# A change to a kernel

A Trainium2 kernel in raw Bass for eight cores. Each change is traced through the code before it is run; then its result is given, and at the end why.

## The inputs

From the reference program:

~~~python
kernel_name = 'mk_seq_preln_d1_jaxref_1024_8058e7'
def setup_inputs(seed: int = 0):
    np.random.seed(seed)
    _w = jnp.asarray
    def _L0_attn_setup():
        import jax, jax.numpy as jnp
        import numpy as np
        import math
        HIDDEN = 1024
        HEADS = 16
        HEAD_DIM = HIDDEN // HEADS
        NUM_FEATURES = 64
        B, N = (4, 4096)
        def _feature_map(x, rf):
            proj = jnp.einsum('bhnd,fd->bhnf', x, rf) / jnp.sqrt(jnp.float32(NUM_FEATURES))
            norm = jnp.linalg.norm(x, axis=-1, keepdims=True)
            return jnp.exp(proj - norm)
        key = jax.random.key(seed)
        ks = jax.random.split(key, 5)
        x = jax.random.normal(ks[0], (B, N, HIDDEN), dtype=jnp.float32)
        w_qkv = jax.random.normal(ks[1], (3 * HIDDEN, HIDDEN), dtype=jnp.float32) / math.sqrt(HIDDEN)
        w_out = jax.random.normal(ks[2], (HIDDEN, HIDDEN), dtype=jnp.float32) / math.sqrt(HIDDEN)
        b_out = jnp.zeros((HIDDEN,), dtype=jnp.float32)
        random_features = jax.random.normal(ks[3], (NUM_FEATURES, HEAD_DIM), dtype=jnp.float32)
        return {'x': x, 'w_qkv': w_qkv, 'w_out': w_out, 'b_out': b_out, 'random_features': random_features}
    _L0_attn_in = _L0_attn_setup()
    def _L0_ffn_setup():
        import jax, jax.numpy as jnp
        import numpy as np
        HIDDEN = 1024
        INTER = 4096
        key = jax.random.key(seed)
        k1, k2, k3, k4, k5 = jax.random.split(key, 5)
        hidden_states = jax.random.normal(k1, (4, 2048, HIDDEN), dtype=jnp.float32)
        W1 = jax.random.normal(k2, (HIDDEN, INTER), dtype=jnp.float32) * (1.0 / np.sqrt(HIDDEN))
        b1 = jax.random.normal(k3, (INTER,), dtype=jnp.float32) * 0.02
        W2 = jax.random.normal(k4, (INTER, HIDDEN), dtype=jnp.float32) * (1.0 / np.sqrt(INTER))
        b2 = jax.random.normal(k5, (HIDDEN,), dtype=jnp.float32) * 0.02
        return {'hidden_states': hidden_states, 'W1': W1, 'b1': b1, 'W2': W2, 'b2': b2}
    _L0_ffn_in = _L0_ffn_setup()
    _d = {
        "L0_attn_x": _L0_attn_in["x"],
        "L0_attn_w_qkv": _L0_attn_in["w_qkv"],
        "L0_attn_w_out": _L0_attn_in["w_out"],
        "L0_attn_b_out": _L0_attn_in["b_out"],
        "L0_attn_random_features": _L0_attn_in["random_features"],
        "L0_ffn_W1": _L0_ffn_in["W1"],
        "L0_ffn_b1": _L0_ffn_in["b1"],
        "L0_ffn_W2": _L0_ffn_in["W2"],
        "L0_ffn_b2": _L0_ffn_in["b2"],
    }
    _x0 = _d["L0_attn_x"]
    _d["L0_attn_x"] = jax.random.normal(jax.random.fold_in(jax.random.key(seed), 1), (8, 2048, 1024), dtype=_x0.dtype)
    del _x0
    return _d
~~~

## The kernel

This version passes the check below. Parts that the changes do not touch are left out, as marked.

~~~python
import math
import numpy as np
from contextlib import ExitStack
import concourse.bass as bass
import concourse.mybir as mybir
from concourse.bass_utils import run_bass_kernel_spmd
F32 = mybir.dt.float32
BF16 = mybir.dt.bfloat16
AF = mybir.ActivationFunctionType
OP = mybir.AluOpType
NCORES = 8
D = 1024
T = 2048
INTER = 4096
NT = T // 128
NC = 4
def build_nc():
    nc = bass.Bass("TRN2", target_bir_lowering=False)
    x_h = nc.dram_tensor("x", [T, D], F32, kind="ExternalInput").ap()
    wq_h = nc.dram_tensor("wq", [2 * 128, 4096], F32, kind="ExternalInput").ap()
    wk_h = nc.dram_tensor("wk", [8 * 128, 1024], F32, kind="ExternalInput").ap()
    wv_h = nc.dram_tensor("wv", [2 * 128, 4096], F32, kind="ExternalInput").ap()
    wo_h = nc.dram_tensor("wo", [2 * 128, 4096], F32, kind="ExternalInput").ap()
    w1_h = nc.dram_tensor("w1", [8 * 128, 4096], F32, kind="ExternalInput").ap()
    w2_h = nc.dram_tensor("w2", [8 * 128, 4096], F32, kind="ExternalInput").ap()
    id_h = nc.dram_tensor("ident", [128, 128], F32, kind="ExternalInput").ap()
    rf2_h = nc.dram_tensor("rf2", [128, 128], F32, kind="ExternalInput").ap()
    obk_h = nc.dram_tensor("obk", [128, 128], F32, kind="ExternalInput").ap()
    nqw_h = nc.dram_tensor("nqw", [128, 64], F32, kind="ExternalInput").ap()
    exp_h = nc.dram_tensor("expf", [128, 1024], F32, kind="ExternalInput").ap()
    bout_h = nc.dram_tensor("bout", [128, 1024], F32, kind="ExternalInput").ap()
    b1_h = nc.dram_tensor("b1", [128, 32], F32, kind="ExternalInput").ap()
    b2_h = nc.dram_tensor("b2", [128, 1024], F32, kind="ExternalInput").ap()
    out_h = nc.dram_tensor("out", [T, D], F32, kind="ExternalOutput").ap()
    es = ExitStack()
    with es:
        def sbuf(n, sh, dt, stack=es):
            return stack.enter_context(nc.sbuf_tensor(n, sh, dt))
        def sem(n):
            return es.enter_context(nc.semaphore(n))
        xr = sbuf("xr", [128, NT * 1024], F32)
        uT = sbuf("uT", [128, NC * 4096], BF16)
        cst = sbuf("cst", [128, 4], F32)
        b1s = sbuf("b1_sb", [128, 32], F32)
        bias = sbuf("bias_rows", [128, 1024], F32)
        ident = sbuf("ident_bf", [128, 128], BF16)
        rf2b = sbuf("rf2_bf", [128, 128], BF16)
        obkb = sbuf("obk_bf", [128, 128], BF16)
        onec = sbuf("onec_bf", [128, 8], BF16)
        nqwb = sbuf("nqw_bf", [128, 64], BF16)
        expfb = sbuf("expf_bf", [128, 1024], BF16)
        ssb = sbuf("s_sb", [128, 8], F32)
        bnst = [sbuf(f"bnst{i}", [128, 12], F32) for i in range(2)]
        mv = sbuf("mv", [128, 2 * 32], F32)
        lnv = sbuf("lnv", [128, 32], F32)
        rstd = sbuf("rstd", [128, 32], F32)
        nkl = sbuf("nkl", [128, 64], F32)
        nk = [sbuf(f"nk{i}", [128, 64], F32) for i in range(NC)]
        ub = [sbuf(f"ub{i}", [128, 1024], BF16) for i in range(2)]
        esq = ExitStack()
        kb2 = sbuf("k2", [128, 4096], BF16, esq)
        kqa = sbuf("ksq_a", [128, 4096], BF16, esq)
        esq.close()
        wqb = sbuf("wq_bf", [128, 8192], BF16)
        esw = ExitStack()
        kb0 = sbuf("k0", [128, 4096], BF16, esw)
        kb1 = sbuf("k1", [128, 4096], BF16, esw)
        esw.close()
        wob = sbuf("wo_bf", [128, 8192], BF16)
        esx = ExitStack()
        wkb = sbuf("wk_bf", [128, 8192], BF16, esx)
        wvb = sbuf("wv_bf", [128, 8192], BF16, esx)
        esx.close()
        esx = ExitStack()
        qp = [sbuf(f"qp{i}", [128, 4096], BF16, esx) for i in range(2)]
        kvb = sbuf("KV_bf", [128, 1024], BF16, esx)
        scols = sbuf("s_cols", [128, 256], BF16, esx)
        rE = sbuf("rE", [128, 512], F32, esx)
        rL = sbuf("rL", [128, 512], F32, esx)
        rRb = sbuf("rRb", [128, 512], BF16, esx)
        ubx = [sbuf(f"ubx{i}", [128, 1024], BF16, esx) for i in range(2)]
        esx.close()
        w2c = [sbuf(f"w2_c{i}", [128, 4096], BF16) for i in range(2)]
        h_odd = sbuf("h_odd", [128, 8192], BF16)
        esy = ExitStack()
        kb3 = sbuf("k3", [128, 4096], BF16, esy)
        kqb = sbuf("ksq_b", [128, 4096], BF16, esy)
        esy.close()
        w2a = [sbuf(f"w2_a{i}", [128, 4096], BF16) for i in range(2)]
        esz = ExitStack()
        kpre = [sbuf(f"kpre{i}", [128, 1024], F32, esz) for i in range(2)]
        kp = [sbuf(f"kp{i}", [128, 1024], BF16, esz) for i in range(2)]
        vb = [sbuf(f"v{i}", [128, 1024], BF16, esz) for i in range(2)]
        esz.close()
        w1a = [sbuf(f"w1_a{i}", [128, 4096], BF16) for i in range(2)]
        ub2 = ub + ubx
# ... lines 97 to 100 left out
        W2s = [w2a, w2c]
        esp = ExitStack()
        Tb = [esp.enter_context(nc.psum_tensor(f"T{i}", [128, 1024], BF16)) for i in range(8)]
        esp.close()
        PP = [es.enter_context(nc.psum_tensor(f"P{i}", [128, 1024], F32)) for i in range(4)]
        def bank(i):
            return PP[i // 2][:, (i % 2) * 512:(i % 2 + 1) * 512]
        TBK = [2 + n % 2 for n in range(16)]
        m_x = [sem(f"x_in{g}") for g in range(NT)]
        m_id, m_rf, m_ob, m_nw, m_ex, m_b1, m_bo, m_b2 = [
            sem(n + "_in") for n in ("ident", "rf", "obk", "nqw", "expf", "b1", "bout", "b2")]
        m_wk = [sem(f"wk_in{i}") for i in range(8)]
        m_wv = [sem(f"wv_in{i}") for i in range(2)]
        m_wq = [sem(f"wq_in{i}") for i in range(2)]
        m_wo = [sem(f"wo_in{i}") for i in range(2)]
        m_w1 = [sem(f"w1_in{i}") for i in range(8)]
        m_w2 = [sem(f"w2_in{i}") for i in range(8)]
        m_tr = [sem(f"tr_in{c}") for c in range(NC)]
        m_out = sem("out_done")
        p_t, p_k, p_nk, p_v, p_p, p_kv, p_ks = [
            sem("pe_" + n) for n in ("tr", "k", "nk", "v", "projk", "kv", "ksum")]
        p_q, p_pj, p_nq, p_den, p_rb, p_m, p_wo, p_h, p_o = [
            sem("pe_" + n) for n in ("q", "projq", "nq", "den", "rb", "m", "wo", "h", "o")]
        a_lnv, a_rs, a_ut, a_k, a_nkl, a_nk, a_kp, a_v, a_kvb, a_q, a_qp, a_rl, a_re, a_rE, a_rn, a_rr, a_m, a_h = [
            sem("act_" + n) for n in ("lnv", "rstd", "uT", "k", "nkl", "nk", "kp", "v", "kvb", "q", "qp", "rl",
                                      "re", "rE", "rn", "rr", "m", "h")]
        a_warm = sem("act_table")
        d_id = sem("dve_ident")
        d_init, d_bn, d_mv, d_u, d_sk, d_kpre, d_ss, d_kz, d_kvb, d_sc, d_sq, d_rD, d_qs, d_m, d_x, d_o = [
            sem("dve_" + n) for n in ("init", "bn", "mv", "u", "sqk", "kpre", "ksum", "kvzero", "kvb", "scols",
                                      "sqq", "rD", "qs", "m", "x", "o")]
        d_b1, d_b2 = sem("dve_bout"), sem("dve_b2")
        N_INIT = 4
        def xt(g):
            return xr[:, g * 1024:(g + 1) * 1024]
        def sp_prog(s):
            def xload(g):
                s.dma_start(out=xt(g), in_=x_h[g * 128:(g + 1) * 128, :]).then_inc(m_x[g], 16)
            for g in range(4):
                xload(g)
            s.wait_ge(m_wk[0], 16)
            for g in range(4, 8):
                xload(g)
            s.wait_ge(m_wk[6], 16)
            for g in range(8, 16):
                xload(g)
            s.wait_ge(d_id, 1)
            s.dma_start(out=bias[:], in_=bout_h).then_inc(m_bo, 16)
            s.dma_start(out=b1s[:], in_=b1_h).then_inc(m_b1, 16)
            s.wait_ge(d_b1, 16)
            s.dma_start(out=bias[:], in_=b2_h).then_inc(m_b2, 16)
            for g in range(NT):
                c = g // 4
                if g % 4 == 0:
                    s.wait_ge(p_q, c * 8 + 8)
                s.wait_ge(d_u, 16 + g + 1)
                s.dma_start(out=uT[:, c * 4096:(c + 1) * 4096].rearrange("p (d t) -> p d t", d=8)
                            [:, :, (g % 4) * 128:(g % 4 + 1) * 128], in_=ub2[g % 4][:],
                            transpose=True).then_inc(m_tr[c], 16)
            for n in range(15):
                s.wait_ge(d_o, 48 + n + 1)
                s.dma_start(out=out_h[n * 128:(n + 1) * 128, :], in_=xt(n)).then_inc(m_out, 16)
            for r in range(2):
                s.wait_ge(d_o, 64 + r)
                s.dma_start(out=out_h[15 * 128:16 * 128, r * 512:(r + 1) * 512],
                            in_=xr[:, 15 * 1024 + r * 512:15 * 1024 + (r + 1) * 512]).then_inc(m_out, 16)
            s.wait_ge(m_out, 17 * 16)
        def pool_prog(g):
            def load(out, in_, s):
                g.dma_start(out=out, in_=in_).then_inc(s, 16)
# ... lines 171 to 179 left out
            load(nqwb[:], nqw_h, m_nw)
            g.wait_ge(p_nk, 3)
            load(wqb[:, 4096:8192], wq_h[128:256, :], m_wq[1])
            g.wait_ge(p_p, 8)
            for i in range(2):
                load(wob[:, i * 4096:(i + 1) * 4096], wo_h[i * 128:(i + 1) * 128, :], m_wo[i])
            g.wait_ge(p_p, 12)
            load(wqb[:, 0:4096], wq_h[0:128, :], m_wq[0])
            def w1(i, dst):
                load(dst, w1_h[i * 128:(i + 1) * 128, :], m_w1[i])
            def w2(i, dst):
                load(dst, w2_h[i * 128:(i + 1) * 128, :], m_w2[i])
            g.wait_ge(p_ks, 16)
            for i in range(2):
                w1(i, W1s[0][i][:])
            g.wait_ge(p_pj, 32)
            g.wait_ge(p_nq, 4)
            for i in range(2):
                w2(i, W2s[0][i][:])
            g.wait_ge(p_wo, 16)
            g.wait_ge(m_tr[3], 64)
            for i in range(2):
                w1(2 + i, W1s[1][i])
                w2(2 + i, W2s[1][i][:])
            for gp in range(2, 4):
                g.wait_ge(p_h, (gp - 1) * 16)
                for i in range(2):
                    w1(2 * gp + i, W1s[gp % 2][i][:] if gp % 2 == 0 else W1s[1][i])
                g.wait_ge(p_o, (gp - 1) * 16)
                for i in range(2):
                    w2(2 * gp + i, W2s[gp % 2][i][:])
        def pe_prog(t):
            free = {}
            def take(*banks):
                for b in banks:
                    for s, v in free.get(b, ()):
                        t.wait_ge(s, v)
            def tr(n):
                b = TBK[n]
                take(b)
                t.wait_ge(d_u, n + 1)
                for dc in range(8):
                    ins = t.transpose(Tb[b][:, dc * 128:(dc + 1) * 128], ub[n % 2][:, dc * 128:(dc + 1) * 128],
                                      ident[:])
                ins.then_inc(p_t, 1)
                free[b] = [(a_ut, n + 1)]
            def kgroup(c, j):
                b = j % 2
                take(b)
                if c == 0:
                    t.wait_ge(m_wk[j], 16)
                if j == 0:
                    t.wait_ge(a_ut, 4 * c + 4)
                for dc in range(8):
                    ins = t.matmul(bank(b), wkb[:, (j * 8 + dc) * 128:(j * 8 + dc + 1) * 128],
                                   uT[:, c * 4096 + dc * 512:c * 4096 + (dc + 1) * 512], start=dc == 0, stop=dc == 7)
                ins.then_inc(p_k, 1)
                free[b] = [(a_k, c * 8 + j + 1)]
            def nkprod(c, b):
                take(b)
                if c == 0:
                    t.wait_ge(m_ob, 16)
                t.wait_ge(d_sk, c * 8 + 8)
                for s4 in range(4):
                    for j in range(8):
                        ins = t.matmul(bank(b)[:, s4 * 16:(s4 + 1) * 16],
                                       kq[c % 2][:, j * 512 + s4 * 128:j * 512 + (s4 + 1) * 128],
                                       obkb[:, 16 * j:16 * (j + 1)], start=j == 0, stop=j == 7)
                ins.then_inc(p_nk, 1)
                free[b] = [(a_nkl, c + 1)]
            def vprod(g):
                c, s4 = g // 4, g % 4
                for r in range(2):
                    b = 4 + r
                    take(b)
                    for dc in range(8):
                        if g == 0 and r == 0 and dc % 4 == 0:
                            t.wait_ge(m_wv[dc // 4], 16)
                        ins = t.matmul(bank(b), uT[:, c * 4096 + dc * 512 + s4 * 128:
                                                   c * 4096 + dc * 512 + (s4 + 1) * 128],
                                       wvb[:, dc * 1024 + r * 512:dc * 1024 + (r + 1) * 512],
                                       start=dc == 0, stop=dc == 7)
                    ins.then_inc(p_v, 1)
                    free[b] = [(a_v, 2 * g + r + 1)]
            def projk(g):
                c, s4 = g // 4, g % 4
                take(2, 3)
                if g == 0:
                    t.wait_ge(m_rf, 16)
                t.wait_ge(a_k, c * 8 + 8)
                for p in range(8):
                    ins = t.matmul(PP[1][:, p * 128:(p + 1) * 128],
                                   kb[c][:, p * 512 + s4 * 128:p * 512 + (s4 + 1) * 128], rf2b[:],
                                   start=True, stop=True)
                ins.then_inc(p_p, 1)
                free[2] = free[3] = [(d_kpre, g + 1)]
            def kvks(g, b):
                t.wait_ge(a_kp, g + 1)
                t.wait_ge(a_v, 2 * g + 2)
                for p in range(8):
                    ins = t.matmul(PP[3][:, p * 128:(p + 1) * 128], vb[g % 2][:, p * 128:(p + 1) * 128],
                                   kp[g % 2][:, p * 128:(p + 1) * 128],
                                   start=g == 0 and p % 4 == 0, stop=g == NT - 1, skip_group_check=True)
                ins.then_inc(p_kv, 1)
                take(b)
                for p in range(8):
                    ins = t.matmul(bank(b)[:, p:p + 1], kp[g % 2][:, p * 128:(p + 1) * 128], onec[:, 0:1],
                                   start=True, stop=True)
                ins.then_inc(p_ks, 1)
                free[b] = [(d_ss, g + 1)]
            def kstage(c):
                for j in range(8):
                    kgroup(c, j)
                    if c >= 1 and j == 1:
                        nkprod(c - 1, 4)
                    if c == 0 and j in (2, 4, 6, 7):
                        tr(4 + (2, 4, 6, 7).index(j))
                    elif 0 < c < 3 and j % 2 == 0:
                        tr(4 * (c + 1) + j // 2)
            def sstage(c):
                for s4 in range(4):
                    g = 4 * c + s4
                    vprod(g)
                    if g == 0:
                        nkprod(3, 0)
                    projk(g)
                    if g > 0:
                        kvks(g - 1, 1)
            def projq(c, p):
                b = 2 + p % 2
                take(b)
                t.wait_ge(a_q, c * 8 + p + 1)
                t.matmul(bank(b), rf2b[:], q_c[:, p * 512:(p + 1) * 512], start=True, stop=True).then_inc(p_pj, 1)
                free[b] = [(a_qp, c * 8 + p + 1)]
            def nqprod(c):
                take(2)
                if c == 0:
                    t.wait_ge(m_nw, 16)
                t.wait_ge(d_sq, c * 8 + 8)
                for a in range(2):
                    for i in range(4):
                        p = 2 * i + a
                        ins = t.matmul(bank(2)[32 * i:32 * (i + 1), :], nqwb[:, 32 * a:32 * (a + 1)],
                                       sqq[:, p * 512:(p + 1) * 512], start=a == 0, stop=a == 1,
                                       tile_position=(0, 32 * i))
                ins.then_inc(p_nq, 1)
                free[2] = [(a_rl, c + 1)]
            def den(c):
                take(3)
                t.wait_ge(a_qp, c * 8 + 8)
                if c == 0:
                    t.wait_ge(d_sc, 4)
                for a in range(2):
                    for i in range(4):
                        p = 2 * i + a
                        ins = t.matmul(bank(3)[32 * i:32 * (i + 1), :], scols[:, 32 * p:32 * (p + 1)],
                                       qp[c % 2][:, p * 512:(p + 1) * 512], start=a == 0, stop=a == 1,
                                       tile_position=(0, 32 * i))
                ins.then_inc(p_den, 1)
                free[3] = [(d_rD, c + 1)]
            def rb(c, p):
                b = 4 + p % 2
                take(b)
                if p == 0:
                    if c == 0:
                        t.wait_ge(m_ex, 16)
                    t.wait_ge(a_rr, c + 1)
                t.matmul(bank(b), expfb[:, p * 128:(p + 1) * 128], rRb[:], start=True, stop=True).then_inc(p_rb, 1)
                free[b] = [(d_qs, c * 8 + p + 1)]
            def mprod(p):
                take(6, 7)
                if p == 0:
                    t.wait_ge(a_kvb, 1)
                    t.wait_ge(d_kvb, 1)
                if p % 4 == 0:
                    t.wait_ge(m_wo[p // 4], 16)
                for r in range(2):
                    ins = t.matmul(bank(6 + r), kvb[:, p * 128:(p + 1) * 128],
                                   wob[:, p * 1024 + r * 512:p * 1024 + (r + 1) * 512], start=True, stop=True)
                ins.then_inc(p_m, 1)
                free[6] = free[7] = [(a_m, p + 1), (d_m, p + 1)]
            def wo(g, lo):
                c, s4 = g // 4, g % 4
                take(lo, lo + 1)
                if s4 == 0:
                    t.wait_ge(d_qs, c * 8 + 8)
                    if c == 0:
                        t.wait_ge(a_m, 8)
                        t.wait_ge(d_m, 8)
                for p in range(8):
                    for r in range(2):
                        ins = t.matmul(bank(lo + r), qp[c % 2][:, p * 512 + s4 * 128:p * 512 + (s4 + 1) * 128],
                                       wob[:, p * 1024 + r * 512:p * 1024 + (r + 1) * 512], start=p == 0, stop=p == 7)
                ins.then_inc(p_wo, 1)
                free[lo] = free[lo + 1] = [(d_x, g + 1)]
            def qstage(c):
                for j in range(8):
                    b = j % 2
                    take(b)
                    if c == 0 and j % 4 == 0:
                        t.wait_ge(m_wq[j // 4], 16)
                    for dc in range(8):
                        ins = t.matmul(bank(b), wqb[:, (j * 8 + dc) * 128:(j * 8 + dc + 1) * 128],
                                       uT[:, c * 4096 + dc * 512:c * 4096 + (dc + 1) * 512],
                                       start=dc == 0, stop=dc == 7)
                    ins.then_inc(p_q, 1)
                    free[b] = [(a_q, c * 8 + j + 1)]
                    if j > 0:
                        projq(c, j - 1)
                    if c == 0:
                        if j == 0:
                            kvks(NT - 1, 4)
                            free[6] = free[7] = [(a_kvb, 1), (d_kvb, 1)]
                        if j >= 3:
                            mprod(j - 3)
                    elif c == 1:
                        if j == 0:
                            den(0)
                        if j < 3:
                            mprod(5 + j)
                        if j >= 4:
                            rb(0, 2 * (j - 4))
                            rb(0, 2 * (j - 4) + 1)
                    else:
                        if 3 <= j <= 6:
                            rb(c - 1, 2 * (j - 3))
                            rb(c - 1, 2 * (j - 3) + 1)
                if c < 2:
                    projq(c, 7)
                    nqprod(c)
            def wostage(c):
                for s4 in range(4):
                    wo(4 * c + s4, 4 + 2 * (s4 % 2))
                    if s4 == 0 and c > 0:
                        projq(c + 1, 7)
                        nqprod(c + 1)
                    if s4 == 1:
                        den(c + 1)
            def ffn1(gp, th, ic):
# ... lines 419 to 426 left out
                for dc in range(8):
                    for r in range(2):
                        ch = 2 * th + r
                        ins = t.matmul(bank(lo + r), w[:, (ic % 4) * 1024 + dc * 128:(ic % 4) * 1024 + (dc + 1) * 128],
                                       uT[:, ch * 4096 + dc * 512:ch * 4096 + (dc + 1) * 512],
                                       start=dc == 0, stop=dc == 7)
                ins.then_inc(p_h, 1)
                free[lo] = free[lo + 1] = [(a_h, (gp * 2 + th) * 8 + ic + 1)]
            def ffn2(gp, th, s8):
# ... lines 436 to 445 left out
                for r, i in order:
# ... lines 447 to 451 left out
                    if last and i == 7:
                        ins.then_inc(p_o, 1)
                if not last:
                    ins.then_inc(p_o, 1)
                free[lo] = free[lo + 1] = [(d_o, blk * 8 + s8 + 1)]
            t.wait_ge(d_id, 1)
            for n in range(4):
                tr(n)
            t.wait_ge(d_init, N_INIT)
            for c in range(NC):
                kstage(c)
# ... lines 463 to 482 left out
        def act_prog(s):
            def ln(n):
                s.wait_ge(d_mv, n + 1)
                s.activation(out=lnv[:, n:n + 1], in_=mv[:, 2 * n + 1:2 * n + 2], func=AF.Ln,
                             bias=cst[:, 0:1]).then_inc(a_lnv, 1)
                s.wait_ge(a_lnv, n + 1)
                s.activation(out=rstd[:, n:n + 1], in_=lnv[:, n:n + 1], func=AF.Exp, scale=-0.5).then_inc(a_rs, 1)
            def ut(n):
                c, s4 = n // 4, n % 4
                s.wait_ge(p_t, n + 1)
                s.copy(out=uT[:, c * 4096:(c + 1) * 4096].rearrange("p (d t) -> p d t", d=8)[:, :, s4 * 128:
                                                                                              (s4 + 1) * 128],
                       in_=Tb[TBK[n]].ap().rearrange("p (d t) -> p d t", d=8)).then_inc(a_ut, 1)
            def kcopy(c, j):
                s.wait_ge(p_k, c * 8 + j + 1)
                s.copy(out=kb[c][:, j * 512:(j + 1) * 512], in_=bank(j % 2)).then_inc(a_k, 1)
            def nkrows(c):
                s.wait_ge(p_nk, c + 1)
                if c > 0:
                    s.wait_ge(a_nk, c)
                s.activation(out=nkl[:], in_=bank(4 if c < 3 else 0)[:, 0:64], func=AF.Ln).then_inc(a_nkl, 1)
                s.wait_ge(a_nkl, c + 1)
                s.activation(out=nk[c][:], in_=nkl[:], func=AF.Exp, scale=0.5).then_inc(a_nk, 1)
            def kstage(c):
                n0 = 4 * (c + 1)
                for j in range(8):
                    if 0 < c < 3 and j == 0:
                        ln(n0 + 1)
                    kcopy(c, j)
                    if c == 0:
                        if j in (0, 2, 4):
                            ln(n0 + j // 2)
                        if j in (2, 4, 6):
                            ut(n0 + j // 2 - 1)
                        if j == 7:
                            ln(n0 + 3)
                            ut(n0 + 3)
                            ln(n0 + 4)
                        continue
                    if j == 1:
                        nkrows(c - 1)
                    if c < 3:
                        if j == 0:
                            ut(n0)
                        elif j == 2:
                            ln(n0 + 2)
                            ut(n0 + 1)
                        elif j == 4:
                            ln(n0 + 3)
                            ut(n0 + 2)
                        elif j == 6:
                            if c < 2:
                                ln(n0 + 4)
                            ut(n0 + 3)
            def sstage(c):
                for s4 in range(4):
                    g = 4 * c + s4
                    for r in range(2):
                        s.wait_ge(p_v, 2 * g + r + 1)
                        if g >= 2:
                            s.wait_ge(p_kv, g - 1)
                        s.copy(out=vb[g % 2][:, r * 512:(r + 1) * 512], in_=bank(4 + r)).then_inc(a_v, 1)
                    if g == 0:
                        nkrows(3)
                    s.wait_ge(d_kpre, g + 1)
                    if g >= 2:
                        s.wait_ge(p_ks, g - 1)
                    s.activation(out=kp[g % 2][:], in_=kpre[g % 2][:], func=AF.Exp).then_inc(a_kp, 1)
            def qcopy(c, j):
                s.wait_ge(p_q, c * 8 + j + 1)
                s.copy(out=q_c[:, j * 512:(j + 1) * 512], in_=bank(j % 2)).then_inc(a_q, 1)
            def qexp(c, p):
                s.wait_ge(p_pj, c * 8 + p + 1)
                s.activation(out=qp[c % 2][:, p * 512:(p + 1) * 512], in_=bank(2 + p % 2), func=AF.Exp,
                             scale=0.125).then_inc(a_qp, 1)
            def mcopy(p):
                s.wait_ge(p_m, p + 1)
                s.copy(out=wob[:, p * 1024:p * 1024 + 512], in_=bank(6)).then_inc(a_m, 1)
            def rows(c):
                s.wait_ge(p_nq, c + 1)
                if c > 0:
                    s.wait_ge(a_rn, c)
                s.activation(out=rE[:], in_=bank(2), func=AF.Ln).then_inc(a_rl, 1)
                s.wait_ge(a_rl, c + 1)
                s.activation(out=rL[:], in_=rE[:], func=AF.Exp, scale=0.5).then_inc(a_re, 1)
                s.wait_ge(a_re, c + 1)
                s.activation(out=rE[:], in_=rL[:], func=AF.Exp, bias=cst[:, 1:2]).then_inc(a_rE, 1)
            def recip(c):
                s.wait_ge(d_rD, c + 1)
                s.activation(out=rL[:], in_=rE[:], func=AF.Ln).then_inc(a_rn, 1)
                s.wait_ge(a_rn, c + 1)
                if c > 0:
                    s.wait_ge(p_rb, 8 * c)
                s.activation(out=rRb[:], in_=rL[:], func=AF.Exp, scale=-1.0).then_inc(a_rr, 1)
            def qstage(c):
                for j in range(8):
                    qcopy(c, j)
                    if c == 0 and j == 0:
                        s.wait_ge(p_kv, NT)
                        s.wait_ge(d_kz, 2)
                        s.copy(out=kvb[0:64, :].rearrange("p (a f) -> p a f", a=8)[:, :, 0:64],
                               in_=PP[3][0:64, :].rearrange("p (a f) -> p a f", a=8)[:, :, 0:64]).then_inc(a_kvb, 1)
                    if c == 1 and j == 0:
                        rows(0)
                    if c >= 2 and j == 0:
                        ln(16 + 4 * (c - 2) + 3)
                    if j > 0:
                        qexp(c, j - 1)
                    if c == 0 and j >= 3:
                        mcopy(j - 3)
                    if c == 1 and j < 3:
                        mcopy(5 + j)
                    if c == 1 and j == 1:
                        recip(0)
                if c < 2:
                    qexp(c, 7)
            def wostage(c):
                n0 = 16 + 4 * c
                if c > 0:
                    qexp(c + 1, 7)
                rows(c + 1)
                ln(n0)
                ln(n0 + 1)
                recip(c + 1)
                ln(n0 + 2)
            def hidden(gp, th, ic):
                blk = 2 * gp + th
                s.wait_ge(p_h, blk * 8 + ic + 1)
                if blk >= 2 and ic == 0:
                    s.wait_ge(p_o, (blk - 1) * 8)
                i = 8 * gp + ic
                s.activation(out=h[blk % 2][:, ic * 1024:(ic + 1) * 1024], in_=PP[(ic + 1) % 2][:], func=AF.Relu,
                             bias=b1s[:, i:i + 1]).then_inc(a_h, 1)
            s.dma_start(out=bias[:, 0:128], in_=id_h).then_inc(m_id, 16)
            s.wait_ge(d_init, N_INIT)
            s.activation(out=lnv[:, 31:32], in_=cst[:, 0:1], func=AF.Ln).then_inc(a_warm, 1)
            ln(0)
# ... lines 620 to 652 left out
        def dve_prog(v):
            def stats(n):
                x = xt(n % 16)
                if n < 16:
                    v.wait_ge(m_x[n], 16)
                else:
                    v.wait_ge(d_x, n - 16 + 1)
                if n >= 2:
                    v.wait_ge(d_mv, n - 1)
                for r in range(2):
                    v.bn_stats(bnst[n % 2][:, 6 * r:6 * (r + 1)], x[:, r * 512:(r + 1) * 512]).then_inc(d_bn, 1)
                v.wait_ge(d_bn, 2 * n + 2)
                v.bn_aggr(mv[:, 2 * n:2 * n + 2], bnst[n % 2].ap().rearrange("p (a b) -> p a b", a=2)
                          ).then_inc(d_mv, 1)
            def norm(n):
                v.wait_ge(a_rs, n + 1)
                if n >= 20:
                    if n % 4 == 0:
                        v.wait_ge(m_tr[(n - 20) // 4], 64)
                elif 2 <= n < 18:
                    v.wait_ge(p_t, n - 1)
                u = ub[n % 2] if n < 16 else ub2[n % 4]
                v.tensor_scalar(out=u[:], in0=xt(n % 16), scalar1=mv[:, 2 * n:2 * n + 1],
                                scalar2=rstd[:, n:n + 1], op0=OP.subtract, op1=OP.mult).then_inc(d_u, 1)
            def sqk(c, j):
                v.wait_ge(a_k, c * 8 + j + 1)
                src = kb[c][:, j * 512:(j + 1) * 512]
                v.tensor_mul(kq[c % 2][:, j * 512:(j + 1) * 512], src, src).then_inc(d_sk, 1)
            def ksum(g, b):
                v.wait_ge(p_ks, g + 1)
                if g > 0:
                    v.wait_ge(d_ss, g)
                v.tensor_add(ssb[:], ssb[:], bank(b)[:, 0:8]).then_inc(d_ss, 1)
            def kstage(c):
                n0 = 4 * (c + 1)
                for j in range(8):
                    if c == 0:
                        sqk(0, j)
                        if j in (0, 2, 4, 6):
                            stats(n0 + j // 2)
                            norm(n0 + j // 2)
                        if j == 7:
                            stats(n0 + 4)
                            norm(n0 + 4)
                    else:
                        if c < 3 and j in (0, 2, 4):
                            stats(n0 + j // 2 + 1)
                        if c < 2 and j == 6:
                            stats(n0 + 4)
                        sqk(c, j)
                        if c < 3 and j in (0, 2, 4):
                            norm(n0 + j // 2 + 1)
                        if c < 2 and j == 6:
                            norm(n0 + 4)
            def sstage(c):
                for s4 in range(4):
                    g = 4 * c + s4
                    v.wait_ge(p_p, g + 1)
                    v.wait_ge(a_nk, c + 1)
                    if g >= 2:
                        v.wait_ge(a_kp, g - 1)
                    v.scalar_tensor_tensor(
                        out=kpre[g % 2].ap().rearrange("p (a f) -> p a f", a=16),
                        in0=PP[1].ap().rearrange("p (a f) -> p a f", a=16), scalar=0.125,
                        in1=nk[c][:, s4 * 16:(s4 + 1) * 16][:, :, None].broadcast_to([128, 16, 64]),
                        op0=OP.mult, op1=OP.subtract).then_inc(d_kpre, 1)
                    if g > 0:
                        ksum(g - 1, 1)
                    if g == 0:
                        v.wait_ge(m_bo, 16)
                    v.tensor_add(xt(g), xt(g), bias[:]).then_inc(d_b1, 1)
            def sqq_(c, j):
                v.wait_ge(a_q, c * 8 + j + 1)
                src = q_c[:, j * 512:(j + 1) * 512]
                v.tensor_mul(sqq[:, j * 512:(j + 1) * 512], src, src).then_inc(d_sq, 1)
            def mcopy(p):
                v.wait_ge(p_m, p + 1)
                v.tensor_copy(wob[:, p * 1024 + 512:(p + 1) * 1024], bank(7)).then_inc(d_m, 1)
            def denom(c):
                v.wait_ge(p_den, c + 1)
                v.wait_ge(a_rE, c + 1)
                v.tensor_add(rE[:], rE[:], bank(3)).then_inc(d_rD, 1)
            def qscale(c, p):
                v.wait_ge(p_rb, c * 8 + p + 1)
                f = qp[c % 2][:, p * 512:(p + 1) * 512]
                v.tensor_mul(f, bank(4 + p % 2), f).then_inc(d_qs, 1)
            def resid(g, lo):
                v.wait_ge(p_wo, g + 1)
                v.wait_ge(d_b1, g + 1)
                v.tensor_add(xt(g), xt(g), PP[lo // 2][:]).then_inc(d_x, 1)
            def qstage(c):
                if c == 0:
                    v.wait_ge(p_v, 2 * NT)
                    v.memset(kvb[:], 0.0).then_inc(d_kz, 1)
                    v.memset(scols[:], 0.0).then_inc(d_kz, 1)
                for j in range(8):
                    sqq_(c, j)
                    if c == 0:
                        if j == 0:
                            v.wait_ge(p_kv, NT)
                            v.wait_ge(d_kz, 2)
                            v.tensor_copy(kvb[64:128, :].rearrange("p (a f) -> p a f", a=8)[:, :, 64:128],
                                          PP[3][64:128, :].rearrange("p (a f) -> p a f", a=8)[:, :, 64:128]
                                          ).then_inc(d_kvb, 1)
                            ksum(NT - 1, 4)
                            v.wait_ge(d_ss, NT)
                            sc_v = scols.ap().rearrange("p (i a r h) -> p i a r h", i=4, a=2, r=8)
                            for a in range(2):
                                for u in range(2):
                                    lo = 64 * u
                                    src = ssb[lo:lo + 64, :].rearrange("p (i a) -> p i a", a=2)[:, :, a:a + 1]
                                    v.tensor_copy(sc_v[lo:lo + 64, :, a, :, 2 * a + u],
                                                  src.broadcast_to([64, 4, 8])).then_inc(d_sc, 1)
                        if j >= 3:
                            mcopy(j - 3)
                    elif c == 1:
                        if j == 0:
                            denom(0)
                        if j < 3:
                            mcopy(5 + j)
                        if j >= 4:
                            qscale(0, 2 * (j - 4))
                            qscale(0, 2 * (j - 4) + 1)
                    else:
                        if j < 2:
                            norm(16 + 4 * (c - 2) + 2 + j)
                        if 3 <= j <= 6:
                            qscale(c - 1, 2 * (j - 3))
                            qscale(c - 1, 2 * (j - 3) + 1)
# ... lines 782 to 794 left out
            def accum(blk, s8):
                g = (blk % 2) * 8 + s8
                lo = 6 if s8 % 2 == 0 else 4
                if blk < 2:
                    v.wait_ge(d_x, g + 1)
                elif blk < 4:
                    v.wait_ge(d_b2, g + 1)
                else:
                    v.wait_ge(d_o, (blk - 2) * 8 + s8 + 1)
                if blk == 7 and s8 == 7:
                    for r in range(2):
                        v.wait_ge(p_o, blk * 8 + s8 + 1 + r)
                        x = xr[:, g * 1024 + r * 512:g * 1024 + (r + 1) * 512]
                        v.tensor_add(x, x, bank(lo + r)).then_inc(d_o, 1)
                else:
                    v.wait_ge(p_o, blk * 8 + s8 + 1)
                    v.tensor_add(xt(g), xt(g), PP[lo // 2][:]).then_inc(d_o, 1)
            v.memset(cst[:, 0:1], 1e-5).then_inc(d_init, 1)
            v.memset(cst[:, 1:2], math.log(1e-6)).then_inc(d_init, 1)
            v.memset(onec[:], 1.0).then_inc(d_init, 1)
            v.memset(ssb[:], 0.0).then_inc(d_init, 1)
            stats(0)
            v.wait_ge(m_id, 16)
            v.tensor_copy(ident[:], bias[:, 0:128]).then_inc(d_id, 1)
            stats(1)
            norm(0)
            stats(2)
            norm(1)
            stats(3)
            norm(2)
            norm(3)
            v.wait_ge(d_init, N_INIT)
            for c in range(NC):
                kstage(c)
# ... lines 829 to 850 left out
            for blk in range(8):
                if blk == 2:
                    v.wait_ge(m_b2, 16)
                    for g in range(NT):
                        v.wait_ge(d_o, g + 1)
                        v.tensor_add(xt(g), xt(g), bias[:]).then_inc(d_b2, 1)
                for s8 in range(8):
# ... lines 858 to 876 left out
    def blocks(w):
        return np.ascontiguousarray(w.reshape(8, 128, 8, 128).transpose(3, 0, 2, 1).reshape(128, 8192))
# ... lines 879 to 903 left out
    def pieces(w, n):
        return np.ascontiguousarray(w.reshape(128, n, -1).transpose(1, 0, 2).reshape(n * 128, -1))
# ... lines 906 to 920 left out
~~~

## The check

Each version is built for the chip and then run in the instruction-level simulator with its race detector on. The run must end, and the outputs must be finite and agree with the reference within bounds. A version can fail by a data race, a semaphore race, a deadlock, NaN or inf, wrong values, a read of memory that it has not written, or a refusal by the build. The simulator fills memory that was never written with NaN and refuses most reads of bytes that still belong to an earlier tile.

## Change 1, to the kernel above

~~~diff
--- before.py
+++ after.py
@@ -46,10 +46,9 @@
         ident = sbuf("ident_bf", [128, 128], BF16)
         rf2b = sbuf("rf2_bf", [128, 128], BF16)
         obkb = sbuf("obk_bf", [128, 128], BF16)
-        onec = sbuf("onec_bf", [128, 8], BF16)
+        onec = sbuf("onec", [128, 8], F32)
         nqwb = sbuf("nqw_bf", [128, 64], BF16)
         expfb = sbuf("expf_bf", [128, 1024], BF16)
-        ssb = sbuf("s_sb", [128, 8], F32)
         bnst = [sbuf(f"bnst{i}", [128, 12], F32) for i in range(2)]
         mv = sbuf("mv", [128, 2 * 32], F32)
         lnv = sbuf("lnv", [128, 32], F32)
@@ -79,6 +78,9 @@
         rL = sbuf("rL", [128, 512], F32, esx)
         rRb = sbuf("rRb", [128, 512], BF16, esx)
         ubx = [sbuf(f"ubx{i}", [128, 1024], BF16, esx) for i in range(2)]
+        esx.close()
+        esx = ExitStack()
+        kacc = sbuf("k_acc", [128, 1024], F32, esx)
         esx.close()
         w2c = [sbuf(f"w2_c{i}", [128, 4096], BF16) for i in range(2)]
         h_odd = sbuf("h_odd", [128, 8192], BF16)
@@ -126,11 +128,11 @@
                                       "re", "rE", "rn", "rr", "m", "h")]
         a_warm = sem("act_table")
         d_id = sem("dve_ident")
-        d_init, d_bn, d_mv, d_u, d_sk, d_kpre, d_ss, d_kz, d_kvb, d_sc, d_sq, d_rD, d_qs, d_m, d_x, d_o = [
-            sem("dve_" + n) for n in ("init", "bn", "mv", "u", "sqk", "kpre", "ksum", "kvzero", "kvb", "scols",
+        d_init, d_bn, d_mv, d_u, d_sk, d_kpre, d_acc, d_kz, d_kvb, d_sc, d_sq, d_rD, d_qs, d_m, d_x, d_o = [
+            sem("dve_" + n) for n in ("init", "bn", "mv", "u", "sqk", "kpre", "kacc", "kvzero", "kvb", "scols",
                                       "sqq", "rD", "qs", "m", "x", "o")]
         d_b1, d_b2 = sem("dve_bout"), sem("dve_b2")
-        N_INIT = 4
+        N_INIT = 3
         def xt(g):
             return xr[:, g * 1024:(g + 1) * 1024]
         def sp_prog(s):
@@ -189,7 +191,8 @@
                 load(dst, w1_h[i * 128:(i + 1) * 128, :], m_w1[i])
             def w2(i, dst):
                 load(dst, w2_h[i * 128:(i + 1) * 128, :], m_w2[i])
-            g.wait_ge(p_ks, 16)
+            g.wait_ge(p_kv, 16)
+            g.wait_ge(d_acc, 16)
             for i in range(2):
                 w1(i, W1s[0][i][:])
             g.wait_ge(p_pj, 32)
@@ -273,7 +276,7 @@
                                    start=True, stop=True)
                 ins.then_inc(p_p, 1)
                 free[2] = free[3] = [(d_kpre, g + 1)]
-            def kvks(g, b):
+            def kvsum(g):
                 t.wait_ge(a_kp, g + 1)
                 t.wait_ge(a_v, 2 * g + 2)
                 for p in range(8):
@@ -281,12 +284,14 @@
                                    kp[g % 2][:, p * 128:(p + 1) * 128],
                                    start=g == 0 and p % 4 == 0, stop=g == NT - 1, skip_group_check=True)
                 ins.then_inc(p_kv, 1)
-                take(b)
+            def ksprod():
+                take(4)
+                t.wait_ge(d_acc, NT)
                 for p in range(8):
-                    ins = t.matmul(bank(b)[:, p:p + 1], kp[g % 2][:, p * 128:(p + 1) * 128], onec[:, 0:1],
+                    ins = t.matmul(bank(4)[:, p:p + 1], kacc[:, p * 128:(p + 1) * 128], onec[:, 0:1],
                                    start=True, stop=True)
                 ins.then_inc(p_ks, 1)
-                free[b] = [(d_ss, g + 1)]
+                free[4] = [(d_sc, 4)]
             def kstage(c):
                 for j in range(8):
                     kgroup(c, j)
@@ -304,7 +309,7 @@
                         nkprod(3, 0)
                     projk(g)
                     if g > 0:
-                        kvks(g - 1, 1)
+                        kvsum(g - 1)
             def projq(c, p):
                 b = 2 + p % 2
                 take(b)
@@ -388,8 +393,10 @@
                         projq(c, j - 1)
                     if c == 0:
                         if j == 0:
-                            kvks(NT - 1, 4)
+                            kvsum(NT - 1)
                             free[6] = free[7] = [(a_kvb, 1), (d_kvb, 1)]
+                        if j == 1:
+                            ksprod()
                         if j >= 3:
                             mprod(j - 3)
                     elif c == 1:
@@ -546,7 +553,8 @@
                         nkrows(3)
                     s.wait_ge(d_kpre, g + 1)
                     if g >= 2:
-                        s.wait_ge(p_ks, g - 1)
+                        s.wait_ge(p_kv, g - 1)
+                        s.wait_ge(d_acc, g - 1)
                     s.activation(out=kp[g % 2][:], in_=kpre[g % 2][:], func=AF.Exp).then_inc(a_kp, 1)
             def qcopy(c, j):
                 s.wait_ge(p_q, c * 8 + j + 1)
@@ -678,11 +686,13 @@
                 v.wait_ge(a_k, c * 8 + j + 1)
                 src = kb[c][:, j * 512:(j + 1) * 512]
                 v.tensor_mul(kq[c % 2][:, j * 512:(j + 1) * 512], src, src).then_inc(d_sk, 1)
-            def ksum(g, b):
-                v.wait_ge(p_ks, g + 1)
-                if g > 0:
-                    v.wait_ge(d_ss, g)
-                v.tensor_add(ssb[:], ssb[:], bank(b)[:, 0:8]).then_inc(d_ss, 1)
+            def featsum(g):
+                v.wait_ge(a_kp, g + 1)
+                if g == 0:
+                    v.tensor_copy(kacc[:], kp[0][:]).then_inc(d_acc, 1)
+                else:
+                    v.wait_ge(d_acc, g)
+                    v.tensor_add(kacc[:], kacc[:], kp[g % 2][:]).then_inc(d_acc, 1)
             def kstage(c):
                 n0 = 4 * (c + 1)
                 for j in range(8):
@@ -716,11 +726,11 @@
                         in0=PP[1].ap().rearrange("p (a f) -> p a f", a=16), scalar=0.125,
                         in1=nk[c][:, s4 * 16:(s4 + 1) * 16][:, :, None].broadcast_to([128, 16, 64]),
                         op0=OP.mult, op1=OP.subtract).then_inc(d_kpre, 1)
-                    if g > 0:
-                        ksum(g - 1, 1)
                     if g == 0:
                         v.wait_ge(m_bo, 16)
                     v.tensor_add(xt(g), xt(g), bias[:]).then_inc(d_b1, 1)
+                    if g > 0:
+                        featsum(g - 1)
             def sqq_(c, j):
                 v.wait_ge(a_q, c * 8 + j + 1)
                 src = q_c[:, j * 512:(j + 1) * 512]
@@ -742,6 +752,7 @@
                 v.tensor_add(xt(g), xt(g), PP[lo // 2][:]).then_inc(d_x, 1)
             def qstage(c):
                 if c == 0:
+                    featsum(NT - 1)
                     v.wait_ge(p_v, 2 * NT)
                     v.memset(kvb[:], 0.0).then_inc(d_kz, 1)
                     v.memset(scols[:], 0.0).then_inc(d_kz, 1)
@@ -754,13 +765,13 @@
                             v.tensor_copy(kvb[64:128, :].rearrange("p (a f) -> p a f", a=8)[:, :, 64:128],
                                           PP[3][64:128, :].rearrange("p (a f) -> p a f", a=8)[:, :, 64:128]
                                           ).then_inc(d_kvb, 1)
-                            ksum(NT - 1, 4)
-                            v.wait_ge(d_ss, NT)
+                        if j == 1:
+                            v.wait_ge(p_ks, 1)
                             sc_v = scols.ap().rearrange("p (i a r h) -> p i a r h", i=4, a=2, r=8)
                             for a in range(2):
                                 for u in range(2):
                                     lo = 64 * u
-                                    src = ssb[lo:lo + 64, :].rearrange("p (i a) -> p i a", a=2)[:, :, a:a + 1]
+                                    src = bank(4)[lo:lo + 64, 0:8].rearrange("p (i a) -> p i a", a=2)[:, :, a:a + 1]
                                     v.tensor_copy(sc_v[lo:lo + 64, :, a, :, 2 * a + u],
                                                   src.broadcast_to([64, 4, 8])).then_inc(d_sc, 1)
                         if j >= 3:
@@ -812,7 +823,6 @@
             v.memset(cst[:, 0:1], 1e-5).then_inc(d_init, 1)
             v.memset(cst[:, 1:2], math.log(1e-6)).then_inc(d_init, 1)
             v.memset(onec[:], 1.0).then_inc(d_init, 1)
-            v.memset(ssb[:], 0.0).then_inc(d_init, 1)
             stats(0)
             v.wait_ge(m_id, 16)
             v.tensor_copy(ident[:], bias[:, 0:128]).then_inc(d_id, 1)
~~~

### Trace

1. Hunks in order.
 - `onec` becomes F32 [128, 8]; `ssb` goes.
 - `kacc` F32 [128, 1024] (4096 B per partition) gets its own `esx` scope, between the `qp…ubx` scope and `w2c`.
 - `d_ss` becomes `d_acc`; `N_INIT` goes from 4 to 3.
 - Pool: the wait `p_ks, 16` before the `w1` loads becomes `p_kv, 16` and `d_acc, 16`.
 - PE: `kvks` splits into `kvsum(g)` (bank pair `PP[3]`) and one `ksprod()` (bank 4, reads `kacc`, `onec`), issued in `qstage(0)` at `j == 1`.
 - ACT: the `kp` reuse wait becomes `p_kv` and `d_acc` at `g - 1`.
 - DVE: `ksum` becomes `featsum`, placed after the bias add, with `featsum(NT - 1)` at the head of `qstage(0)`; the `scols` copies move to `j == 1` and read `bank(4)`; the `ssb` memset goes.

2. Addresses of `kacc`. Let B be the offset after `wob`. The first `esx` places `wkb` at B..B+16383 and `wvb` at B+16384..B+32767, then closes. The second places `qp[0]` at B..B+8191, `qp[1]` at B+8192..B+16383, then `kvb`, `scols`, `rE`, `rL`, `rRb` and `ubx`, then closes. The third places `kacc` at B..B+4095. After its close, `w2c[0]` starts at B too. So `kacc` shares bytes with `wkb[:, 0:2048]`, `qp[0][:, 0:2048]` and `w2c[0][:, 0:2048]`. Three users have to be kept apart by semaphores.

3. Is `wkb` dead before `kacc` is first written? The first write is `featsum(0)`, after `a_kp >= 1`. Its last reader is `kgroup(3, 7)`, whose `p_k` reaches 32; ACT copies after that and raises `a_k` to 32. DVE itself waits for `a_k` 32 in `sqk(3, 7)`, before `sstage(0)`. That overlap closes with `v.wait_ge(a_k, c * 8 + j + 1)`.

4. The sum itself. `featsum(0)` copies `kp[0]` into `kacc`, so no zeroing is needed. `featsum(1)` waits for `d_acc` 1 and adds `kp[1]`; `featsum(8)` waits for 8 and adds `kp[0]`; `featsum(15)` waits for 15 and brings `d_acc` to 16. Each waits for `a_kp` at g+1. `ksprod` contracts the 128 tokens of each 128-feature block with ones, both operands fp32, one column per p into bank 4. The result has the meaning that `ssb` had, column p on 128 partitions.

5. Reuse of `kp`. At g=2, ACT overwrites `kp[0]` after `p_kv >= 1` (`kvsum(0)` done) and `d_acc >= 1` (`featsum(0)` done). At g=15 it waits for 14 of each, which covers index 13, the previous user of `kp[1]`. Both readers are covered.

6. Can these waits form a cycle? For g=2 ACT needs `p_kv` 1, raised by PE after `projk(1)`, and `d_acc` 1, raised in DVE's iteration 1 after `a_kp` 1. DVE's iteration 2 needs `p_p` 3 and `a_kp` 1 before `kpre`, then `a_kp` 2 for `featsum(1)`; exp(1) needs no more than `d_kpre` 2. At the end `featsum(15)` needs `a_kp` 16, and exp(15) needs `p_kv` 14 and `d_acc` 14, both already issued for. `ksprod` needs `d_acc` 16, which DVE raises at the start of `qstage(0)`. DVE at `j == 1` needs `p_ks` 1 and, before it, `a_q` 2, both from PE work not behind DVE's own block. No cycle appears.

7. Bank 4. `take(4)` in `ksprod` waits for `free[4] = [(a_v, 31)]`, left by `vprod(15)` with r=0. DVE reads after `p_ks >= 1`, and the next writer, `rb(0, 0)`, takes `(d_sc, 4)`. Four `scols` copies raise `d_sc` to 4. Each column is a single start/stop matmul, so clearing the bank's bits damages no partial sum. `den(0)` keeps its `d_sc` wait. The copies use one PSUM input on DVE into SBUF, which is permitted.

8. Initialisation. Three memsets remain before `d_init`: two for `cst` and one for `onec`. That agrees with `N_INIT = 3`, and `onec` is written under its own name before PE passes its `d_init` wait.

9. Pool loads. `W1s[0]` is defined in left-out lines; if it is `w1a`, it shares bytes with `kpre`, `kp` and `vb`. Its gate asks for `p_kv` 16 and `d_acc` 16, which covers the last readers of `kp` and `vb`; exp(15) precedes both. `w2c` loads come after `p_pj` 32 at the earliest, long after `ksprod` on the in-order PE stream.

10. Question: is `kacc` finished with before `qp[0]` is written? `qexp(0, p)` writes `qp[0][:, p*512:(p+1)*512]`, 1024 B each. So p=0 covers B..B+1023, which is `kacc[:, 0:256]`, the operand of `ksprod`'s first two matmuls. PE's order at `j == 1` of `qstage(0)` is: eight q matmuls (`p_q` to 2), then `projq(c, j - 1)`, that is `projq(0, 0)`, raising `p_pj` to 1, and only then `ksprod()`, which may still stall on `d_acc` and `take(4)`.

11. ACT's side. At j=0: `qcopy(0, 0)`, then the `kvb` copy after `p_kv >= 16` and `d_kz >= 2`. At j=1: `qcopy(0, 1)` after `p_q >= 2`, then `qexp(0, 0)` whose only wait is `s.wait_ge(p_pj, c * 8 + p + 1)`, value 1. That value comes from `projq(0, 0)`, which precedes `ksprod` on PE. Nothing ACT has waited on is raised by `ksprod`: `p_ks` is awaited only by DVE. The `d_kz` memsets follow `featsum(15)` on DVE, so they bear on DVE's last update of `kacc`, not on PE's read of it.

12. Might a later wait cover it? `qexp(0, 1)` waits for `p_pj` 2, and `projq(0, 1)` is issued at `j == 2` after `ksprod`; MATMULs complete in program order according to the TensorE page of the Trainium skill, so p=1..3 are ordered. Only `qexp(0, 0)` is exposed. It writes bf16 exponentials over `kacc[:, 0:256]` while PE may be loading those columns as fp32 weights. Before the change PE read `kp`, which does not lie on `qp`, so this overlap is new.

13. Weighing. Sums, semaphore counts, bank 4 and the init count hold. The one fault is PE's read of `kacc` in `ksprod` against ACT's write in `qexp(0, 0)` on the same SBUF bytes, with no semaphore path from the former to the latter. PE may often win in time, but the race detector judges ordering, so the forecast is a data race reported in `qstage(0)`, ahead of any wrong value.

Verdict before the run: it fails with a data race (chance of passing: 5 in 100).

### Result

The version failed with a data race.

~~~text
RaceCondition: Single-core race (core 0)
WRITE(qp0) without proper synchronization with prior op READ(k_acc) which is PE instruction #1042, but this WRITE is only synchronized with PE instructions through #1041.
Prior Instruction I-1290 :  PE Matmult out=[dt.float32@P2_set:[[1024, 128], [1, 1]]] in=[dt.float32@onec_set:[[8, 128], [1, 1]], dt.float32@k_acc_set:[[1024, 128], [1, 128]]] start_tensor_calc=True stop_tensor_calc=True tile_size=(128, 128) tile_position=(0, 0) 
Current Instruction I-4869 : ACT Activation out=[dt.bfloat16@qp0_set:[[4096, 128], [1, 512]]] in=[dt.float32@P1_set:[[1024, 128], [1, 512]], 0, 0.125, 0] func=ActivationFunctionType.Exp  update:S[act_qp]++1
~~~

## Trying a fix

Step 12 found this fault: the READ(k_acc) at PE #1042 belongs to `ksprod`, and the WRITE(qp0) is `qexp(0, 0)`. ACT knows PE only through #1041, its `p_pj` 1 from `projq(0, 0)`. The repair must make that write wait for `p_ks` 1.

~~~diff
--- before.py
+++ after.py
@@ -562,4 +562,6 @@
             def qexp(c, p):
                 s.wait_ge(p_pj, c * 8 + p + 1)
+                if c == 0 and p == 0:
+                    s.wait_ge(p_ks, 1)
                 s.activation(out=qp[c % 2][:, p * 512:(p + 1) * 512], in_=bank(2 + p % 2), func=AF.Exp,
                              scale=0.125).then_inc(a_qp, 1)
~~~

`p_ks` rises once, on the last matmul of `ksprod`, so all eight reads of `kacc` precede `qexp(0, 0)` and every later write to `qp[0]`. The new risk is a deadlock, but `ksprod` needs only `a_v` 31 and `d_acc` 16, and neither depends on `qexp(0, 0)`. A second fault in left-out lines or in the fp32 contraction remains possible, though the printed counts and bank 4 handover look sound. Chance of passing: 92 in 100.

The patched version passed the check.

The run confirms that with `p_ks` 1 awaited the check passes; the patched version was not run on a chip, and no run tested the other hunks alone. The patch cures the fault. It gives up any overlap of `qexp(0, 0)` with `ksprod`, though only its first two matmuls read those bytes. "The repair must make that write wait for `p_ks` 1" is too strong: calling `ksprod()` right after `kvsum(NT - 1)` also orders it, by the code; that form was not run.

## Why change 1 failed

The deciding rule, shown by the message and the code: a wait on a matmul's increment covers PE work up to that matmul, not the next one. Before the change, the earlier tenant of these `qp[0]` bytes was `wkb`. Its last reader, `kgroup(3, 7)`, is issued before any `projq`, so ACT's `p_pj` wait already covered it.

On a chip the order is equally missing, and the overview page calls unsynchronised access a real hazard. But ACT has already waited for `d_kz` 2, raised by DVE after `featsum(15)`, so PE probably reads first. Actual harm is not run.

The trace in hindsight. Steps 2 and 10 to 12 decided it. The message confirms the pair and that `k_acc` and `qp0` share bytes; that both start at the same byte comes from the scopes in the code.

Step 10 is false in "may still stall on `d_acc` and `take(4)`" as to `take(4)`: `kvsum(15)` at `j == 0` already made PE wait for `a_v` 32, above the 31 in `free[4]`. The finding does not depend on it. Step 6 is inexact in "both from PE work": `a_q` 2 is raised by ACT's `qcopy(0, 1)`, which waits for `p_q` 2 and stands behind ACT's wait for `d_kz` 2. DVE raises that count before its `j` loop, so the step's finding of no cycle stands.

Step 9 says that `W1s[0]` stands in left-out lines, and its check there is conditional. The patched version keeps every hunk of the change and passed, so the simulator accepts together the sums, counts and bank 4 use that steps 4 to 8 closed.

To carry over. When a new scratch buffer is laid over a buffer that a later stage writes, find each later write to the shared bytes and the counts that its engine has waited for by then. Then check that every engine's last access to the scratch buffer is ordered before that write: it is a compute access issued no later than the compute instruction that makes one of those increments, on the same in-order engine, or is ordered before the write by another chain of semaphores or an explicit drain.
